# A change to a kernel

A Trainium2 kernel in raw Bass. Each change is traced through the code before it is run; then its result is given, and at the end why.

## The inputs

From the reference program:

~~~python
kernel_name = 'mk_vit_tower_postln_d1_tok_img1024_r4_00a3bc'
~~~

The reference program's inputs, by name, type and shape:

~~~text
x: float32 [64, 3, 96, 96]
L0_tok_W: float32 [256, 768]
L0_tok_b: float32 [256]
L0_tok_cls_token: float32 [1, 1, 256]
L0_tok_pos_embed: float32 [1, 37, 256]
L0_attn_Wq: float32 [256, 1024]
L0_attn_Wkv: float32 [256, 2048]
L0_attn_Wout: float32 [1024, 256]
L0_attn_b_out: float32 [256]
L0_attn_pos_emb: float32 [64, 64]
L0_ffn_router_w: float32 [256, 8]
L0_ffn_gate_w: float32 [8, 256, 256]
L0_ffn_up_w: float32 [8, 256, 256]
L0_ffn_down_w: float32 [8, 256, 256]
L0_ffn_shared_gate_w: float32 [256, 512]
L0_ffn_shared_up_w: float32 [256, 512]
L0_ffn_shared_down_w: float32 [512, 256]
~~~

## The kernel

This version passes the check below. Parts that the changes do not touch are left out, as marked.

~~~python
from contextlib import ExitStack
import concourse.bass as bass
from concourse import mybir
ALU = mybir.AluOpType
ACT = mybir.ActivationFunctionType
F32 = mybir.dt.float32
I16 = mybir.dt.int16
I32 = mybir.dt.int32
U32 = mybir.dt.uint32
AX_X = mybir.AxisListType.X
def vit_tower(nc, x, tok_w, tok_b, cls_token, pos_embed, wq, wkv, wout, b_out, cope_emb,
              router_w, gate_w, up_w, down_w, sh_gate_w, sh_up_w, sh_down_w, out):
    P = 128
    IMGS, CH, SIDE, _ = x.shape
    EMB, PD = tok_w.shape
    TOK = pos_embed.shape[1]
    PATCH = 16
    NPH = SIDE // PATCH
    KE = EMB // P
    KP = PD // P
    INNER = wq.shape[1]
    DH = cope_emb.shape[0]
    HEADS = INNER // DH
    FT = INNER // P
    NEXP, _, FF = gate_w.shape
    SH = sh_gate_w.shape[1] // FF
    TOPK = 2
    TPG = 3
    ROWS = TPG * TOK
    G = -(-IMGS // TPG)
    XR = TPG * CH * NPH
    NPAT = TPG * NPH * NPH
# ... lines 33 to 40 left out
    TOKENS = G * ROWS
    CAP = -(-G * ROWS // P) * P
    NT = (TOPK * G * ROWS - NEXP) // P + NEXP
# ... lines 44 to 46 left out
    with ExitStack() as ctx:
        def sb(name, shape, dt=F32):
            return ctx.enter_context(nc.sbuf_tensor(name, shape, dt))
        def sem(name):
            return ctx.enter_context(nc.semaphore(name))
        tokT = sb("tokT", [P, KP, EMB])
        wq_sb = sb("wq_sb", [P, KE, INNER])
        wkv_sb = sb("wkv_sb", [P, KE, 2 * INNER])
# ... lines 55 to 63 left out
        cope_nat = sb("cope_nat", [P, DH])
# ... lines 65 to 72 left out
        x_sb = sb("x_sb", [XR, PATCH * SIDE])
        xp_sb = sb("xp_sb", [XR, NPH, PATCH * PATCH])
        patT = sb("patT", [P, 2, NPH, XR])
        hT = sb("hT", [P, KE, TPG, TOK])
        htok = sb("htok", [P, EMB])
        qT = sb("qT", [P, FT, ROWS])
        qBD = sb("qBD", [P, FT, 2, ROWS])
        kT = sb("kT", [P, FT, ROWS])
# ... lines 81 to 116 left out
        topi = sb("topi", [P, 8], U32)
# ... lines 118 to 126 left out
        ids = sb("ids", [P, TOPK], U32)
        rec = sb("rec", [P, REC])
        slotu = sb("slotu", [P, TOPK], U32)
# ... lines 130 to 132 left out
        hidT = sb("hidT", [P, 2, KE, P])
# ... lines 134 to 136 left out
        no_ids = sb("no_ids", [P, SLOTS // P], U32)
        tile_no = sb("tile_no", [P, NT])
        past = sb("past", [P, NT, NEXP])
        cnt = sb("cnt", [P, 3, NEXP])
        tl = sb("tl", [P, 3, NT])
        tile_expert = sb("tile_expert", [P, NT], I32)
# ... lines 143 to 148 stand in the diff
        xg = attn[:].rearrange("p h b j -> p (h b j)")[:, :4 * EMB].rearrange("p (b e) -> p b e", b=4)
        NB = 4
        last_a = wkv_sb[:].rearrange("p k n -> p (k n)")
# ... lines 152 to 154 left out
        recc = wq_sb[:].rearrange("p k n -> p (k n)")[:, :NB * REC].rearrange("p (b e) -> p b e", b=NB)
# ... lines 156 to 161 left out
        ids_d = nc.dram_tensor("ids_d", [SLOTS, 1], U32, kind="Internal").ap()
        y_d = nc.dram_tensor("y_d", [TOPK * TOKENS, EMB], F32, kind="Internal").ap()
        ps_g = ctx.enter_context(nc.psum_tensor("ps_g", [P, 2, 512], F32))
        ps_t = ctx.enter_context(nc.psum_tensor("ps_t", [P, 2, 512], F32))
        ps_e = ctx.enter_context(nc.psum_tensor("ps_e", [P, 2, 512], F32))
        ps_s = ctx.enter_context(nc.psum_tensor("ps_s", [P, 512], F32))
        ps_acc = ctx.enter_context(nc.psum_tensor("ps_acc", [P, 512], F32))
        w_tok = sem("w_tok")
        w_q = sem("w_q")
        w_kv = sem("w_kv")
# ... lines 172 to 184 left out
        hT_ready = sem("hT_ready")
        qk_done = sem("qk_done")
        qk_sb = sem("qk_sb")
# ... lines 188 to 193 left out
        v_ready = sem("v_ready")
        ht_done = sem("ht_done")
        ht_sb = sem("ht_sb")
# ... lines 197 to 206 left out
        res1_done = sem("res1_done")
# ... lines 208 to 223 left out
        sum_read = sem("sum_read")
        rec_ready = sem("rec_ready")
        h1_stored = sem("h1_stored")
        rec_stored = sem("rec_stored")
        ids_stored = sem("ids_stored")
        ids_zeroed = sem("ids_zeroed")
# ... lines 230 to 235 stand in the diff
        tile_xt = sem("tile_xt")
        tile_xt_sb = sem("tile_xt_sb")
        tile_gu = sem("tile_gu")
# ... lines 239 to 244 left out
        tile_stored = [sem(f"tile_stored_{i}") for i in range(4)]
# ... lines 246 to 260 left out
        NFF = SH
        N_CONSTS = 17
        def first(g):
            return isinstance(g, int) and g == 0
# ... lines 265 to 270 left out
        def apart(eng):
            eng.nop(nofuse=True)
        block = ctx.enter_context(nc.Block())
        @block.sync
        def _(sp):
            def load_x(g, row):
                if not first(g):
                    sp.wait_ge(xp_ready, g)
                sp.dma_start(x_sb[:, :], x_rows[bass.ds(row, XR), :]).then_inc(x_in, 16)
            def store_rows(g, row):
                sp.wait_ge(h1_ready, g + 1)
                for j in range(TOPK):
                    sp.dma_start(h1_d[bass.ds(row + j * TOKENS, ROWS), :], h1[:ROWS]).then_inc(h1_stored, 16)
                sp.wait_ge(rec_ready, g + 1)
                sp.dma_start(rec_d[bass.ds(row, ROWS), :], rec[:ROWS]).then_inc(rec_stored, 16)
# ... lines 286 to 290 left out
            for h in range(2):
                sp.dma_start(cope_nat[DH * h:DH * h + DH, :], cope_emb).then_inc(w_small, 16)
            sp.dma_start(wq_sb[:, :, :], wq.rearrange("(t p) n -> p t n", p=P)).then_inc(w_q, 16)
            sp.dma_start(wkv_sb[:, :, :], wkv.rearrange("(t p) n -> p t n", p=P)).then_inc(w_kv, 16)
# ... lines 295 to 297 left out
            for t in range(KE):
                rows = slice(P * t, P * t + P)
                for j, w in enumerate((sh_gate_w, sh_up_w)):
                    sp.dma_start(sgu_sb[:, :, t, j, :], w[rows, :].rearrange("p (s f) -> p s f", f=FF)
                                 ).then_inc(w_ffn, 16)
                for j, w in enumerate((gate_w, up_w)):
# ... lines 304 to 310 left out
            load_x(1, XR)
            with sp.Fori(2, G - 1) as t:
                load_x(t, t * XR)
                store_rows(t - 2, (t - 2) * ROWS)
            load_x(G - 1, (IMGS - TPG) * CH * NPH)
            for g in range(G - 3, G):
                store_rows(g, g * ROWS)
            def load_ids(t, b):
                slot = nc.sync.value_load(tile_slot[0:1, bass.ds(t, 1)], min_val=0, max_val=SLOTS - P)
                sp.dma_start(ids_in[:, b:b + 1], ids_d[bass.ds(slot, P), :]).then_inc(tile_ids[b], 16)
# ... lines 321 to 332 left out
            def load_rec(g, row, b):
                sp.dma_start(recc[:ROWS, b], rec_d[bass.ds(row, ROWS), :]).then_inc(rec_in[b], 16)
                for j in range(TOPK):
                    sp.dma_start(yc[:ROWS, b, j], y_d[bass.ds(row + j * TOKENS, ROWS), :]).then_inc(rec_in[b], 16)
            def store(g, row, b, lo):
                sp.wait_ge(out_ready, g + 1)
                n = (ROWS - lo) // 16 * 16
                sp.dma_start(out_rows[bass.ds(row, n), :], outc[lo:lo + n, b]).then_inc(stored[b], 16)
# ... lines 341 to 343 left out
            for b in range(4):
                sp.wait_ge(tile_stored[b], 16 * -(-(NT - b) // 4))
            for g in range(NB):
                load_rec(g, g * ROWS, g)
            with sp.Fori(0, (G - 2) // NB - 1) as four:
                for b in range(NB):
                    g = four * NB + b
# ... lines 351 to 364 left out
        def _(pool):
            for buf in (qBD, cope_bd, gate):
# ... lines 367 to 377 left out
            for table, pattern, row in ((slot0, [[CAP, NEXP]], 0), (tile_no, [[1, NT]], 0), (idf, [[0, 1]], 1)):
# ... lines 379 to 392 left out
            def regroup(g):
                pool.wait_ge(x_in, g * 16 + 16)
                if not first(g):
                    pool.wait_ge(xt_done, g * 2)
                apart(pool)
                nc.gpsimd.tensor_copy(xp_sb[:, :, :].rearrange("p r (i w) -> p r i w", w=PATCH),
                                      x_sb[:, :].rearrange("p (i r w) -> p r i w", r=NPH, w=PATCH)
                                      ).then_inc(xp_ready, 1)
            def stage1(g):
                pool.wait_ge(ht_sb, g + 1)
                if first(g):
# ... lines 404 to 408 left out
            def scatter(f):
                pool.wait_ge(rec_ready, f + 1)
                apart(pool)
                for j in range(TOPK):
                    nc.gpsimd.indirect_dma_start(
                        ids_d[:, :], bass.IndirectOffsetOnAxis(ap=slotu[:ROWS, j:j + 1], axis=0),
# ... lines 415 to 419 left out
            with pool.Fori(1, G - 1) as t:
# ... lines 421 to 426 left out
            scatter(G - 2)
            norm(G - 1, var1, ve1, rs1, rstd1)
            scatter(G - 1)
# ... lines 430 to 437 stand in the diff
                apart(pool)
# ... lines 439 to 464 stand in the diff
                                        ).then_inc(rstd2, 1)
            with pool.Fori(0, G) as t:
# ... lines 467 to 481 stand in the diff
                pt = patT[:, :, :, :].rearrange("p h c (b k r) -> p h c b k r", b=TPG, k=CH)
                for m in range(KE):
                    for k in range(KP):
# ... lines 485 to 503 stand in the diff
                    for i in range(HB):
                        h = HB * s + i
                        mm = nc.tensor.matmul(banks[:ROWS, i // 4, i % 4 * ROWS:(i % 4 + 1) * ROWS],
                                              qBD[:, h // 2, h % 2], kT[:, h // 2], start=True, stop=True)
                    mm.then_inc(sim_done, 1)
            def cope_and_v(g):
                for f in range(FT):
                    c = f % 4 * 2 * SLP
                    mm = nc.tensor.matmul(ps_e[:ROWS, f // 4, c:c + 2 * SLP], qT[:, f], cope_bd[:, :, :],
                                          start=True, stop=True)
                mm.then_inc(cope_done, 1)
                for s, bank in enumerate([ps_g[:, 0], ps_g[:, 1]]):
                    for k in range(KE):
                        mm = nc.tensor.matmul(bank[:ROWS], hT[:, k],
                                              wkv_sb[:, k, INNER + 512 * s:INNER + 512 * s + 512],
                                              start=(k == 0), stop=(k == KE - 1))
                    mm.then_inc(v_done, 1)
                for k in range(KE):
                    mm = nc.tensor.transpose(ps_t[:ROWS, 1, k * P:(k + 1) * P],
                                             hT[:, k].rearrange("p b t -> p (b t)"), ident[:])
                mm.then_inc(ht_done, 1)
            def attend(g, ahead):
                if ahead is not None:
                    pe.wait_ge(sim_sb, ahead * 2 + 2)
                pe.wait_ge(attn_ready, g + 1)
                for s in range(4):
                    bank = (ps_g[:, s] if s < 2 else ps_t[:, s - 2])
                    for i in range(4):
                        mm = nc.tensor.transpose(bank[:ROWS, i * ROWS:(i + 1) * ROWS], attn[:ROWS, 4 * s + i],
                                                 ident[:ROWS, :ROWS])
                    mm.then_inc(at_done, 1)
                pe.wait_ge(v_ready, g * 2 + 2)
                for odd in range(2):
                    for h in range(odd, HEADS, 2):
# ... lines 538 to 540 left out
                        mm = nc.tensor.matmul(ps_e[odd * DH:odd * DH + DH, f // 4, f % 4 * ROWS:(f % 4 + 1) * ROWS],
                                              v_sb[:ROWS, h * DH:h * DH + DH], attnT[:ROWS, h],
# ... lines 543 to 545 left out
                if first(g):
                    pe.wait_ge(w_o, 32)
                for f in range(FT):
                    if f % 4 == 0:
                        pe.wait_ge(ot_sb, g * 2 + f // 4 + 1)
# ... lines 551 to 560 stand in the diff
                mm.then_inc(h1t_done, 1)
                pe.wait_ge(h1t_sb, f + 1)
                for k in range(KE):
# ... lines 564 to 571 stand in the diff
                                              start=(k == 0), stop=(k == KE - 1))
# ... lines 573 to 586 stand in the diff
                    for k in range(KE):
# ... lines 588 to 593 stand in the diff
                nc.tensor.matmul(ps_s[:ROWS, EMB:EMB + NEXP], ones[:ROWS, :ROWS], earlier[:ROWS],
                                 start=False, stop=True).then_inc(rank_done, 1)
            pe.wait_ge(w_tok, 16)
            pe.wait_ge(consts, N_CONSTS)
            for s, bank in enumerate([ps_g[:, 0], ps_g[:, 1], ps_t[:, 0]]):
                for j in range(2):
                    for m in range(KE):
                        mm = nc.tensor.transpose(bank[:, j * EMB + m * P:j * EMB + m * P + P],
# ... lines 602 to 604 left out
            for m in range(KE):
                mm = nc.tensor.transpose(ps_t[:, 1, m * (TOK + 2):(m + 1) * (TOK + 2)],
                                         pe_nat[:, m * P:(m + 1) * P], ident[:TOK + 2, :TOK + 2])
            mm.then_inc(setup_t, 1)
# ... lines 609 to 627 stand in the diff
            x_banks = [ps_s, ps_acc]
            def transpose_x(t, turn, b):
                pe.wait_ge(tile_x[b], turn * 16 + 16)
                for k in range(KE):
                    mm = nc.tensor.transpose(x_banks[b % 2][:, k * P:(k + 1) * P], xg[:, b, k * P:(k + 1) * P],
                                             ident[:])
                mm.then_inc(tile_xt, 1)
            def expert(t):
                return nc.tensor.value_load(tile_expert[0:1, bass.ds(t, 1)], min_val=0, max_val=NEXP - 1)
            def gate_up_tile(t, i, e):
                pe.wait_ge(tile_xt_sb, t + 1)
                for k in range(KE):
                    mm = nc.tensor.matmul(ps_g[:, i], xgT[:, i, k],
# ... lines 641 to 658 stand in the diff
                                          down_sb[:, bass.ds(e, 1), k].rearrange("p o f -> p (o f)"),
                                          start=(k == 0), stop=(k == KE - 1))
# ... lines 661 to 690 stand in the diff
                    if not first(g):
                        act.wait_ge(logits, g)
                    nc.scalar.copy(split(simS, 0, TOK)[:, 2 * s:2 * s + 2],
                                   banks[:ROWS, :, :4 * ROWS].rearrange("p k (h r) -> p k h r", h=4)[:, :, :, :TOK]
                                   ).then_inc(sim_first, 1)
            def score_tanh(g):
                act.wait_ge(sim_sb, g * 2 + 2)
                nc.scalar.activation(th[:ROWS], simS[:ROWS], ACT.Tanh, scale=0.5 * SCALE).then_inc(tanh_sb, 1)
            def v_and_h(g):
                for s, bank in enumerate([ps_g[:, 0], ps_g[:, 1]]):
                    act.wait_ge(v_done, g * 2 + s + 1)
                    nc.scalar.copy(v_sb[:ROWS, 512 * s:512 * s + 512], bank[:ROWS]).then_inc(v_ready, 1)
                act.wait_ge(ht_done, g + 1)
                if not first(g):
                    act.wait_ge(res1_done, g)
                nc.scalar.copy(htok[:ROWS], ps_t[:ROWS, 1, :EMB]).then_inc(ht_sb, 1)
            def attend(g):
                for s in range(2):
                    act.wait_ge(o_done, g * 2 + s + 1)
                    nc.scalar.copy(oT[:, 4 * s:4 * s + 4],
                                   ps_e[:, s, :4 * ROWS].rearrange("p (f r) -> p f r", f=4)).then_inc(ot_sb, 1)
            def softmax_exp(g):
                act.wait_ge(logits, g + 1)
                nc.scalar.activation(ex[:ROWS], lg[:ROWS], ACT.Exp).then_inc(exp_ready, 1)
            def spread(g):
# ... lines 716 to 722 stand in the diff
                def gate_tanh(i):
                    act.wait_ge(gu_done, f * NFF + i + 1)
                    nc.scalar.activation(thg[:ROWS, i % 2], ps_g[:ROWS, (i + 1) % 2, :FF], ACT.Tanh, scale=0.5
                                         ).then_inc(thg_ready, 1)
                gate_tanh(0)
                act.wait_ge(rlg_ready, f + 1)
# ... lines 729 to 762 stand in the diff
                nc.scalar.copy(xgT[:, i], x_banks[i][:, :EMB].rearrange("p (k r) -> p k r", k=KE)
                               ).then_inc(tile_xt_sb, 1)
# ... lines 765 to 785 stand in the diff
                def __init__(self, sem, per):
                    self.sem, self.per, self.n = sem, per, 0
                def did(self, ins):
# ... lines 789 to 799 left out
            def embed(g):
                dve.wait_ge(emb_done, g + 1)
                for m in range(KE):
                    src = ps_t[:, 0, m * NPAT:(m + 1) * NPAT].rearrange("p (c b r) -> p c b r", c=NPH, b=TPG)
                    dst = hT[:, m, :, 1:].rearrange("p b (r c) -> p c b r", c=NPH)
                    pos = posb[:, m, 1:].rearrange("p (r c) -> p c r", c=NPH).unsqueeze(2).to_broadcast(
                        [P, NPH, TPG, NPH])
                    V.tensor_tensor(dst, src, pos, ALU.add).then_inc(hT_ready, 1)
# ... lines 808 to 810 left out
            def scores(g):
                for s, banks in enumerate([ps_g, ps_t]):
                    dve.wait_ge(sim_first, g * 2 + s + 1)
                    src = banks[:ROWS, :, :4 * ROWS].rearrange("p k (h r) -> p k h r", h=4)
                    dst = split(simS, 0, TOK)[:, 2 * s:2 * s + 2]
                    for b in range(1, TPG):
                        apart(dve)
                        own = own_img[:ROWS, b:b + 1].unsqueeze(2).unsqueeze(3).to_broadcast([ROWS, 2, 4, TOK])
                        ins = V.copy_predicated(dst, own, src[:, :, :, b * TOK:(b + 1) * TOK])
                        if b < TPG - 1:
                            A.did(ins)
                            A.settle(g)
                        else:
                            ins.then_inc(sim_sb, 1)
            def cope(g, part):
                if part == 0:
                    dve.wait_ge(tanh_sb, g + 1)
                    A.did(V.tensor_scalar(gate[:ROWS, :, 1:1 + TOK], th[:ROWS], -0.5, 0.5, ALU.mult, ALU.add))
                if part == 1:
# ... lines 830 to 832 left out
                if part == 2:
# ... lines 834 to 839 left out
                if part == 3:
                    A.settle(g)
                    A.did(V.tensor_scalar(flat(dE), flat(dI), 62, None, ALU.bitwise_and))
                    for n, d in enumerate(SHIFTS):
# ... lines 844 to 848 left out
                if part == 4:
                    dve.wait_ge(cope_done, g + 1)
                    for n, d in enumerate(SHIFTS):
                        A.settle(g)
                        apart(dve)
                        A.did(V.copy_predicated(table[:, :, :, 0:SL - d], halves(bit[:, n], 0, SL - d),
                                                table[:, :, :, d:SL]))
                if part == 5:
# ... lines 857 to 860 left out
                    apart(dve)
                    A.did(V.copy_predicated(halves(nb, 0, TOK), halves(qpos, 0, TOK), table[:, :, :, 2:2 + TOK]))
                    A.did(V.tensor_scalar(flat(q).bitcast(U32), flat(q).bitcast(U32), 0x7FFFFFFF, None,
                                          ALU.bitwise_and))
                if part == 6:
# ... lines 866 to 881 left out
            def attention(g):
                keep = same_img[:ROWS].rearrange("p b j -> p (b j)").unsqueeze(1).to_broadcast([ROWS, 4, ROWS])
                for s in range(4):
                    bank = (ps_g[:, s] if s < 2 else ps_t[:, s - 2])
                    dve.wait_ge(at_done, g * 4 + s + 1)
                    V.tensor_tensor(attnT[:ROWS, 4 * s:4 * s + 4],
                                    bank[:ROWS, :4 * ROWS].rearrange("p (h r) -> p h r", h=4), keep, ALU.mult
                                    ).then_inc(at_sb, 1)
            def softmax_norm(g):
                dve.wait_ge(exp_ready, g + 1)
                S.did(V.tensor_reduce(den[:ROWS], ex[:ROWS], AX_X, ALU.add))
                S.settle(g)
                S.did(V.reciprocal(rden[:ROWS], den[:ROWS]))
                S.settle(g)
                V.tensor_tensor(lg[:ROWS], ex[:ROWS], rden[:ROWS].unsqueeze(2).to_broadcast([ROWS, HEADS, TOK]),
                                ALU.mult).then_inc(weights, 1)
            def norm1(g):
                dve.wait_ge(proj_done, g + 1)
                dve.wait_ge(htok_ready, g + 1)
                V.tensor_tensor(res1[:ROWS], ps_s[:ROWS, :EMB], htok[:ROWS], ALU.add).then_inc(res1_done, 1)
                dve.wait_ge(res1_done, g + 1)
                S.did(V.bn_stats(st1[:ROWS], res1[:ROWS]))
                S.settle(g)
                apart(dve)
                S.did(V.bn_aggr(mv1[:ROWS], st1[:ROWS]))
                S.settle(g)
                V.tensor_scalar(ve1[:ROWS], mv1[:ROWS, 1:2], EPS, None, ALU.add).then_inc(var1, 1)
                if not first(g):
                    dve.wait_ge(h1_stored, g * 16 * TOPK)
                    dve.wait_ge(h1t_done, g)
                dve.wait_ge(rstd1, g + 1)
                V.tensor_scalar(h1[:ROWS], res1[:ROWS], mv1[:ROWS, 0:1], rs1[:ROWS], ALU.subtract, ALU.mult
                                ).then_inc(h1_ready, 1)
                S.end()
            def router(f, part):
                if part == 0:
                    dve.wait_ge(rout_done, f + 1)
                    F.did(V.tensor_reduce(rmax[:ROWS], ps_s[:ROWS, :NEXP], AX_X, ALU.max))
                    F.settle(f)
                    V.tensor_scalar(rlg[:ROWS], ps_s[:ROWS, :NEXP], rmax[:ROWS], None, ALU.subtract
                                    ).then_inc(rlg_ready, 1)
                if part == 1:
# ... lines 924 to 928 left out
                    apart(dve)
                    F.did(V.max(top[:ROWS], rsc[:ROWS]))
                    F.settle(f)
                    apart(dve)
# ... lines 933 to 940 left out
            def hidden_sum(f):
                if not first(f):
# ... lines 943 to 945 left out
                V.tensor_tensor(rec[:ROWS, :EMB], ps_acc[:ROWS, :EMB], h1[:ROWS], ALU.add).then_inc(sum_read, 1)
                F.did(V.tensor_copy(rec[:ROWS, EMB:EMB + TOPK], top[:ROWS, :TOPK]))
            def slots(f):
                dve.wait_ge(rank_done, f + 1)
                F.did(V.tensor_tensor(slot8[:ROWS], ps_s[:ROWS, EMB:EMB + NEXP], slot0[:ROWS], ALU.add))
# ... lines 951 to 962 left out
            def hidden(f, i):
                bank = ps_g[:ROWS, (i + 1) % 2]
                dve.wait_ge(thg_ready, f * NFF + i + 1)
                F.did(V.scalar_tensor_tensor(sg[:ROWS, i % 2], thg[:ROWS, i % 2], 1.0, bank[:, :FF],
                                             ALU.add, ALU.mult))
                F.settle(f)
# ... lines 969 to 984 stand in the diff
            V.tensor_copy(posT[:], ps_t[:, 1, :KE * (TOK + 2)].rearrange("p (m t) -> p m t", m=KE)
                          ).then_inc(tables, 1)
            dve.wait_ge(tables, 1)
            for m in range(KE):
                V.tensor_scalar(posb[:, m, 1:], posT[:, m, 1:TOK], posT[:, m, TOK:TOK + 1], None, ALU.add
                                ).then_inc(tables, 1)
                V.tensor_tensor(hT[:, m, :, 0:1], posT[:, m, 0:1].unsqueeze(1).to_broadcast([P, TPG, 1]),
                                posT[:, m, TOK + 1:].unsqueeze(1).to_broadcast([P, TPG, 1]), ALU.add
                                ).then_inc(tables, 1)
            for h in range(2):
                part = slice(DH * h, DH * h + DH)
                V.tensor_copy(cope_bd[part, h, :SL], cope_nat[part, SL - 1::-1]).then_inc(tables, 1)
            dve.wait_ge(consts, N_CONSTS)
            V.tensor_copy(own_img[:], same_img[:, :, 0]).then_inc(tables, 1)
# ... lines 999 to 1020 stand in the diff
            ffn(G - 1, None)
            W = Steps(dve_tab, 0)
            dve.wait_ge(counted, 1)
            tiles_of, through, one8 = cnt[:, 0], cnt[:, 1], cnt[:, 2]
            W.did(V.tensor_scalar(tiles_of, ps_s[:, EMB:EMB + NEXP], (P - 1) / 2, 1.0 / P, ALU.add, ALU.mult))
# ... lines 1026 to 1031 left out
            by_tile = [P, NT, NEXP]
# ... lines 1033 to 1051 left out
            def hidden_tile(t, i):
                dve.wait_ge(tile_tanh, t + 1)
                V.scalar_tensor_tensor(sg[:, i], thg[:, i], 1.0, ps_g[:, i, :FF], ALU.add, ALU.mult
                                       ).then_inc(dve_tile, 1)
                dve.wait_ge(dve_tile, t + 1)
                V.scalar_tensor_tensor(hid[:, i], sg[:, i], 0.5, ps_g[:, i, FF:], ALU.mult, ALU.mult
                                       ).then_inc(tile_hid, 1)
            def y_tile(t, turn, b):
                if turn is not None:
                    dve.wait_ge(tile_stored[(b + 2) % 4], turn * 16)
# ... lines 1062 to 1067 left out
            with dve.Fori(1, NT // 4) as four:
                for b in range(4):
                    hidden_tile(four * 4 + b + 1, (b + 1) % 2)
                    y_tile(four * 4 + b, four + b // 2, b)
            hidden_tile(NT - 1, 1)
            y_tile(NT - 2, NT // 4, 0)
            y_tile(NT - 1, NT // 4, 1)
            L = Steps(dve_last, 4)
            def add_experts(turn, b):
                g = turn * NB + b
                dve.wait_ge(rec_in[b], (turn + 1) * 16 * (1 + TOPK))
# ... lines 1079 to 1085 left out
                apart(dve)
                L.did(V.bn_stats(stc[:ROWS, b], res))
                L.settle(g)
                apart(dve)
                L.did(V.bn_aggr(mvc[:ROWS, b], stc[:ROWS, b]))
                L.settle(g)
                V.tensor_scalar(vec[:ROWS, bass.ds(g, 1)], mvc[:ROWS, b, 1:2], EPS, None, ALU.add).then_inc(var2, 1)
                L.end()
            def norm2(turn, b):
                g = turn * NB + b
                if not first(turn):
                    dve.wait_ge(stored[b], turn * 32)
                dve.wait_ge(rstd2, g + 1)
                V.tensor_scalar(outc[:ROWS, b], resc[:ROWS, b], mvc[:ROWS, b, 0:1], rsc2[:ROWS, bass.ds(g, 1)],
# ... lines 1100 to 1133 left out
~~~

## The check

Each version is built for the chip and then run in the instruction-level simulator with its race detector on. The run must end, and the outputs must be finite and agree with the reference within bounds. A version can fail by a data race, a semaphore race, a deadlock, NaN or inf, wrong values, a read of memory that it has not written, or a refusal by the build. The simulator fills memory that was never written with NaN and refuses most reads of bytes that still belong to an earlier tile. The race detector takes semaphore waits and drains, with what follows from them, as order. Queue order serves between TensorE's matmuls and transposes, except in the row-tile case below; on another engine it does not order a compute instruction's write after an earlier compute instruction's read, whatever the distance. It also counts as data races, when nothing orders them, two engines on one PSUM bank and 32-partition quadrant, reads included; two matmuls from different row tiles of one tiling mode into one bank and quadrant; and two Pool instructions in which different Q7 cores both read or both write the same 16 partitions, the cores being counted from each operand's start partition. A wait on an engine's compute instruction covers its earlier compute instructions. Most reads of SBUF or PSUM bytes last written under another tensor's name are refused, padding included.

## Change 1, to the kernel above

~~~diff
--- before.py
+++ after.py
@@ -143,6 +143,7 @@
         tile_slot = sb("tile_slot", [P, NT], I32)
         ids_in = sb("ids_in", [P, 4], U32)
         ids_t = sb("ids_t", [P, 4], U32)
+        ids_y = sb("ids_y", [P, 4], U32)
         spare = attnT[:].rearrange("p h r -> p (h r)")
         xgT = spare[:, :4 * P].rearrange("p (i k r) -> p i k r", i=2, k=KE)
         y_sb = spare[:, 4 * P:4 * P + 2 * EMB].rearrange("p (i e) -> p i e", i=2)
@@ -230,6 +231,7 @@
         counted = sem("counted")
         tiles_ready = sem("tiles_ready")
         ids_taken = sem("ids_taken")
+        ids_kept = sem("ids_kept")
         xg_zeroed = sem("xg_zeroed")
         tile_ids = [sem(f"tile_ids_{i}") for i in range(4)]
         tile_x = [sem(f"tile_x_{i}") for i in range(4)]
@@ -430,8 +432,6 @@
             LAST_ID = TOPK * TOKENS - 1
             def gather_x(t, turn, b):
                 pool.wait_ge(tile_ids[b], turn * 16 + 16)
-                if not first(turn):
-                    pool.wait_ge(tile_stored[b], turn * 16)
                 apart(pool)
                 nc.gpsimd.tensor_copy(ids_t[:, b:b + 1], ids_in[:, b:b + 1]).then_inc(ids_taken, 1)
                 pool.wait_ge(ids_taken, t + 1)
@@ -439,26 +439,41 @@
                 nc.gpsimd.indirect_dma_start(xg[:, b], None, h1_d[:, :],
                                              bass.IndirectOffsetOnAxis(ap=ids_t[:, b:b + 1], axis=0),
                                              bounds_check=LAST_ID, oob_is_err=False).then_inc(tile_x[b], 16)
+            def keep_ids(t, turn, b):
+                pool.wait_ge(tile_x[b], turn * 16 + 16)
+                if not first(turn):
+                    pool.wait_ge(tile_stored[b], turn * 16)
+                apart(pool)
+                nc.gpsimd.tensor_copy(ids_y[:, b:b + 1], ids_t[:, b:b + 1]).then_inc(ids_kept, 1)
+                pool.wait_ge(ids_kept, t + 1)
             def scatter_y(t, b):
                 pool.wait_ge(tile_y_sb, t + 1)
                 apart(pool)
-                nc.gpsimd.indirect_dma_start(y_d[:, :], bass.IndirectOffsetOnAxis(ap=ids_t[:, b:b + 1], axis=0),
+                nc.gpsimd.indirect_dma_start(y_d[:, :], bass.IndirectOffsetOnAxis(ap=ids_y[:, b:b + 1], axis=0),
                                              y_sb[:, b % 2], None, bounds_check=LAST_ID, oob_is_err=False
                                              ).then_inc(tile_stored[b], 16)
             pool.wait_ge(h1_stored, 16 * TOPK * G)
             nc.gpsimd.memset(xg[:], 0.0).then_inc(xg_zeroed, 1)
             pool.wait_ge(xg_zeroed, 1)
-            gather_x(0, 0, 0)
-            gather_x(1, 0, 1)
+            for t in range(4):
+                gather_x(t, 0, t)
             for b in range(4):
-                gather_x(b + 2, (b + 2) // 4, (b + 2) % 4)
+                keep_ids(b, 0, b)
+                pool.wait_ge(tile_xt, b + 1)
+                gather_x(b + 4, 1, b)
                 scatter_y(b, b)
-            with pool.Fori(1, NT // 4) as four:
+            with pool.Fori(1, NT // 4 - 1) as four:
                 for b in range(4):
-                    gather_x(four * 4 + b + 2, four + (b + 2) // 4, (b + 2) % 4)
+                    keep_ids(four * 4 + b, four, b)
+                    pool.wait_ge(tile_xt, four * 4 + b + 1)
+                    gather_x(four * 4 + b + 4, four + 1, b)
                     scatter_y(four * 4 + b, b)
-            scatter_y(NT - 2, 0)
-            scatter_y(NT - 1, 1)
+            for t in range(NT - 6, NT):
+                keep_ids(t, t // 4, t % 4)
+                if t + 4 < NT:
+                    pool.wait_ge(tile_xt, t + 1)
+                    gather_x(t + 4, t // 4 + 1, t % 4)
+                scatter_y(t, t % 4)
             def norm_last(g):
                 pool.wait_ge(var2, g + 1)
                 nc.gpsimd.tensor_tensor(rsc2[:ROWS, bass.ds(g, 1)], vec[:ROWS, bass.ds(g, 1)], neg_half[:ROWS], ALU.pow
@@ -467,15 +482,16 @@
                 norm_last(t)
         @block.tensor
         def _(pe):
-            def project(g):
+            def embed(g):
                 if not first(g):
-                    pe.wait_ge(v_ready, g * 2)
-                    pe.wait_ge(ht_sb, g)
+                    pe.wait_ge(res1_done, g)
+                    if not (isinstance(g, int) and g == 1):
+                        pe.wait_ge(sum_read, g - 1)
                 pe.wait_ge(xp_ready, g + 1)
                 apart(pe)
-                for half in range(2):
+                for half, bank in enumerate([ps_s, ps_acc]):
                     for c in range(NPH):
-                        mm = nc.tensor.transpose(ps_g[:, half, c * XR:(c + 1) * XR],
+                        mm = nc.tensor.transpose(bank[:, c * XR:(c + 1) * XR],
                                                  xp_sb[:, c, P * half:P * half + P], ident[:XR, :XR])
                     mm.then_inc(xt_done, 1)
                 pe.wait_ge(xt_sb, g * 2 + 2)
@@ -485,19 +501,23 @@
                         mm = nc.tensor.matmul(ps_t[:, 0, m * NPAT:(m + 1) * NPAT], tokT[:, k, m * P:(m + 1) * P],
                                               pt[:, k % 2, :, :, k // 2, :], start=(k == 0), stop=(k == KP - 1))
                 mm.then_inc(emb_done, 1)
-                pe.wait_ge(hT_ready, (g + 1) * KE)
-                if first(g):
-                    pe.wait_ge(w_q, 16)
-                    pe.wait_ge(w_kv, 16)
-                banks = [ps_t[:, 1], ps_g[:, 0], ps_g[:, 1], ps_t[:, 0]]
-                for s, bank in enumerate(banks):
-                    w = wq_sb if s < 2 else wkv_sb
-                    for f in range(4):
-                        c = (4 * (s % 2) + f) * P
-                        for k in range(KE):
-                            mm = nc.tensor.matmul(bank[:, f * ROWS:(f + 1) * ROWS], w[:, k, c:c + P],
-                                                  hT[:, k], start=(k == 0), stop=(k == KE - 1))
-                    mm.then_inc(qk_done, 1)
+            def qk(g, s):
+                if s == 0:
+                    pe.wait_ge(hT_ready, (g + 1) * KE)
+                    if not first(g):
+                        pe.wait_ge(ht_sb, g)
+                        pe.wait_ge(v_ready, g * 2)
+                    else:
+                        pe.wait_ge(w_q, 16)
+                        pe.wait_ge(w_kv, 16)
+                bank = [ps_t[:, 1], ps_g[:, 0], ps_g[:, 1], ps_t[:, 0]][s]
+                w = wq_sb if s < 2 else wkv_sb
+                for f in range(4):
+                    c = (4 * (s % 2) + f) * P
+                    for k in range(KE):
+                        mm = nc.tensor.matmul(bank[:, f * ROWS:(f + 1) * ROWS], w[:, k, c:c + P],
+                                              hT[:, k], start=(k == 0), stop=(k == KE - 1))
+                mm.then_inc(qk_done, 1)
             def score(g):
                 pe.wait_ge(qk_sb, g * 4 + 4)
                 for s, banks in enumerate([ps_g, ps_t]):
@@ -551,10 +571,9 @@
                     mm = nc.tensor.matmul(ps_s[:ROWS, :EMB], oT[:, f], wout_sb[:, f, :],
                                           start=(f == 0), stop=(f == FT - 1))
                 mm.then_inc(proj_done, 1)
-            def ffn(f, after):
+            def ffn(f, after, ahead):
                 pe.wait_ge(h1_ready, f + 1)
-                if after is not None:
-                    pe.wait_ge(v_ready, after * 2 + 2)
+                pe.wait_ge(v_ready, after * 2 + 2)
                 for k in range(KE):
                     mm = nc.tensor.transpose(ps_g[:, 0, k * ROWS:(k + 1) * ROWS], h1[:ROWS, k * P:(k + 1) * P],
                                              ident[:ROWS, :ROWS])
@@ -564,8 +583,7 @@
                     mm = nc.tensor.matmul(ps_s[:ROWS, :NEXP], h1T[:, k], rw_sb[:, k, :],
                                           start=(k == 0), stop=(k == KE - 1))
                 mm.then_inc(rout_done, 1)
-                if after is not None:
-                    pe.wait_ge(ht_sb, after + 1)
+                pe.wait_ge(ht_sb, after + 1)
                 def gate_up(i):
                     for k in range(KE):
                         mm = nc.tensor.matmul(ps_g[:ROWS, (i + 1) % 2], h1T[:, k], sgu_sb[:, i, k],
@@ -573,14 +591,17 @@
                     mm.then_inc(gu_done, 1)
                 gate_up(0)
                 gate_up(1)
+                if ahead is not None:
+                    qk(ahead, 0)
                 for i in range(NFF):
                     pe.wait_ge(hid_ready, f * NFF + i + 1)
                     for k in range(KE):
-                        mm = nc.tensor.transpose(ps_t[:, i % 2, k * ROWS:(k + 1) * ROWS],
+                        mm = nc.tensor.transpose(ps_t[:, 0, (KE * i + k) * ROWS:(KE * i + k + 1) * ROWS],
                                                  hid[:ROWS, i % 2, k * P:(k + 1) * P], ident[:ROWS, :ROWS])
                     mm.then_inc(hidt_done, 1)
-                    if i + 2 < NFF:
-                        gate_up(i + 2)
+                    if ahead is not None and i == NFF - 1:
+                        qk(ahead, 1)
+                for i in range(NFF):
                     pe.wait_ge(hidt_sb, f * NFF + i + 1)
                     if i == 0:
                         pe.wait_ge(sum_read, f + 1)
@@ -588,6 +609,9 @@
                         mm = nc.tensor.matmul(ps_acc[:ROWS, :EMB], hidT[:, i % 2, k, :ROWS], sdown_sb[:, i * KE + k],
                                               start=(i == 0 and k == 0), stop=(i == NFF - 1 and k == KE - 1))
                 mm.then_inc(ffn_done, 1)
+                if ahead is not None:
+                    qk(ahead, 2)
+                    qk(ahead, 3)
                 pe.wait_ge(chosen_ready, f + 1)
                 nc.tensor.matmul(ps_s[:ROWS, EMB:EMB + NEXP], earlier_than[:ROWS, :ROWS], chosen[:ROWS],
                                  start=True, stop=False)
@@ -609,19 +633,33 @@
             pe.wait_ge(setup_sb, 3)
             pe.wait_ge(tables, 8)
             pe.wait_ge(zeroed, 3)
-            project(0)
+            embed(0)
+            for part in range(4):
+                qk(0, part)
             score(0)
             pe.wait_ge(sim_sb, 2)
             cope_and_v(0)
+            embed(1)
             pe.wait_ge(w_ffn, N_W_FFN)
-            with pe.Fori(1, G) as t:
-                project(t)
+            for part in range(4):
+                qk(1, part)
+            score(1)
+            attend(0, 1)
+            cope_and_v(1)
+            embed(2)
+            with pe.Fori(2, G - 1) as t:
+                ffn(t - 2, t - 1, t)
                 score(t)
                 attend(t - 1, t)
                 cope_and_v(t)
-                ffn(t - 1, t)
+                embed(t + 1)
+            ffn(G - 3, G - 2, G - 1)
+            score(G - 1)
+            attend(G - 2, G - 1)
+            cope_and_v(G - 1)
+            ffn(G - 2, G - 1, None)
             attend(G - 1, None)
-            ffn(G - 1, None)
+            ffn(G - 1, G - 1, None)
             pe.wait_ge(rec_ready, G)
             nc.tensor.matmul(ps_s[:, EMB:EMB + NEXP], ones[:ROWS, :], earlier[:ROWS], start=True, stop=True
                              ).then_inc(counted, 1)
@@ -641,18 +679,17 @@
                                           gu_sb[:, bass.ds(e, 1), k].rearrange("p o j f -> p (o j f)"),
                                           start=(k == 0), stop=(k == KE - 1))
                 mm.then_inc(tile_gu, 1)
-            def tile(turn, b, last):
+            def tile(turn, b, ahead):
                 t, i = turn * 4 + b, b % 2
-                e = expert(t)
-                if not last:
-                    transpose_x(t + 1, turn + (b + 1) // 4, (b + 1) % 4)
                 pe.wait_ge(tile_hid, t + 1)
                 for k in range(KE):
                     mm = nc.tensor.transpose(ps_t[:, i, k * P:(k + 1) * P], hid[:, i, k * P:(k + 1) * P], ident[:])
                 mm.then_inc(tile_hidt, 1)
-                if not last:
-                    e_next = expert(t + 1)
-                    gate_up_tile(t + 1, 1 - i, e_next)
+                if ahead >= 3:
+                    transpose_x(t + 3, turn + (b + 3) // 4, (b + 3) % 4)
+                if ahead >= 2:
+                    gate_up_tile(t + 2, i, expert(t + 2))
+                e = expert(t)
                 pe.wait_ge(tile_hidt_sb, t + 1)
                 for k in range(KE):
                     mm = nc.tensor.matmul(ps_e[:, i, :EMB], hidT[:, i, k],
@@ -661,30 +698,33 @@
                 mm.then_inc(tile_y, 1)
             pe.wait_ge(tiles_ready, 1)
             transpose_x(0, 0, 0)
+            transpose_x(1, 0, 1)
             gate_up_tile(0, 0, expert(0))
-            with pe.Fori(0, NT // 4) as four:
+            transpose_x(2, 0, 2)
+            gate_up_tile(1, 1, expert(1))
+            with pe.Fori(0, NT // 4 - 1) as four:
                 for b in range(4):
-                    tile(four, b, False)
-            tile(NT // 4, 0, False)
-            tile(NT // 4, 1, True)
+                    tile(four, b, 3)
+            for t in range(NT - 6, NT):
+                tile(t // 4, t % 4, min(3, NT - 1 - t))
         @block.scalar
         def _(act):
-            def project(g):
-                for half in range(2):
+            def embed(g):
+                for half, bank in enumerate([ps_s, ps_acc]):
                     act.wait_ge(xt_done, g * 2 + half + 1)
-                    nc.scalar.copy(patT[:, half], ps_g[:, half, :NPH * XR].rearrange("p (c n) -> p c n", n=XR)
+                    nc.scalar.copy(patT[:, half], bank[:, :NPH * XR].rearrange("p (c n) -> p c n", n=XR)
                                    ).then_inc(xt_sb, 1)
-                banks = [ps_t[:, 1], ps_g[:, 0], ps_g[:, 1], ps_t[:, 0]]
-                for s, bank in enumerate(banks):
-                    act.wait_ge(qk_done, g * 4 + s + 1)
-                    src = bank[:, :4 * ROWS].rearrange("p (f r) -> p f r", f=4)
-                    if s < 2:
-                        fs = slice(4 * s, 4 * s + 4)
-                        nc.scalar.copy(qBD[:DH, fs, 0], src[:DH])
-                        nc.scalar.copy(qBD[DH:, fs, 1], src[DH:])
-                        nc.scalar.copy(qT[:, fs], src).then_inc(qk_sb, 1)
-                    else:
-                        nc.scalar.copy(kT[:, 4 * (s - 2):4 * (s - 2) + 4], src).then_inc(qk_sb, 1)
+            def qk(g, s):
+                bank = [ps_t[:, 1], ps_g[:, 0], ps_g[:, 1], ps_t[:, 0]][s]
+                act.wait_ge(qk_done, g * 4 + s + 1)
+                src = bank[:, :4 * ROWS].rearrange("p (f r) -> p f r", f=4)
+                if s < 2:
+                    fs = slice(4 * s, 4 * s + 4)
+                    nc.scalar.copy(qBD[:DH, fs, 0], src[:DH])
+                    nc.scalar.copy(qBD[DH:, fs, 1], src[DH:])
+                    nc.scalar.copy(qT[:, fs], src).then_inc(qk_sb, 1)
+                else:
+                    nc.scalar.copy(kT[:, 4 * (s - 2):4 * (s - 2) + 4], src).then_inc(qk_sb, 1)
             def score(g):
                 for s, banks in enumerate([ps_g, ps_t]):
                     act.wait_ge(sim_done, g * 2 + s + 1)
@@ -716,7 +756,7 @@
                 act.wait_ge(weights, g + 1)
                 nc.scalar.copy(attn[:ROWS], lg[:ROWS].unsqueeze(2).to_broadcast([ROWS, HEADS, TPG, TOK])
                                ).then_inc(attn_ready, 1)
-            def ffn(f):
+            def ffn(f, ahead):
                 act.wait_ge(h1t_done, f + 1)
                 nc.scalar.copy(h1T[:], ps_g[:, 0, :KE * ROWS].rearrange("p (k r) -> p k r", k=KE)
                                ).then_inc(h1t_sb, 1)
@@ -729,34 +769,50 @@
                 nc.scalar.activation(rexp[:ROWS], rlg[:ROWS], ACT.Exp, accum_out=rsum[:ROWS]
                                      ).then_inc(rexp_ready, 1)
                 gate_tanh(1)
+                if ahead is not None:
+                    qk(ahead, 0)
                 for i in range(NFF):
                     act.wait_ge(hidt_done, f * NFF + i + 1)
-                    nc.scalar.copy(hidT[:, i % 2, :, :ROWS], ps_t[:, i % 2, :KE * ROWS].rearrange("p (k r) -> p k r", k=KE)
+                    nc.scalar.copy(hidT[:, i % 2, :, :ROWS],
+                                   ps_t[:, 0, KE * i * ROWS:KE * (i + 1) * ROWS].rearrange("p (k r) -> p k r", k=KE)
                                    ).then_inc(hidt_sb, 1)
-                    if i + 2 < NFF:
-                        gate_tanh(i + 2)
+                if ahead is not None:
+                    for part in range(1, 4):
+                        qk(ahead, part)
             act.wait_ge(setup_t, 3)
             for s, bank in enumerate([ps_g[:, 0], ps_g[:, 1], ps_t[:, 0]]):
                 nc.scalar.copy(tokT[:, 2 * s:2 * s + 2], bank.rearrange("p (j e) -> p j e", j=2)
                                ).then_inc(setup_sb, 1)
             act.wait_ge(zeroed, 3)
-            project(0)
-            score(0)
-            score_tanh(0)
-            v_and_h(0)
-            with act.Fori(1, G) as t:
-                project(t)
+            def middle(t):
                 softmax_exp(t - 1)
                 score(t)
                 spread(t - 1)
                 score_tanh(t)
                 attend(t - 1)
                 v_and_h(t)
-                ffn(t - 1)
+            embed(0)
+            for part in range(4):
+                qk(0, part)
+            score(0)
+            score_tanh(0)
+            v_and_h(0)
+            embed(1)
+            for part in range(4):
+                qk(1, part)
+            middle(1)
+            embed(2)
+            with act.Fori(2, G - 1) as t:
+                ffn(t - 2, t)
+                middle(t)
+                embed(t + 1)
+            ffn(G - 3, G - 1)
+            middle(G - 1)
+            ffn(G - 2, None)
             softmax_exp(G - 1)
             spread(G - 1)
             attend(G - 1)
-            ffn(G - 1)
+            ffn(G - 1, None)
             x_banks = [ps_s, ps_acc]
             def x_in_sbuf(t, i):
                 act.wait_ge(tile_xt, t + 1)
@@ -765,21 +821,25 @@
             def tanh_tile(t, i):
                 act.wait_ge(tile_gu, t + 1)
                 nc.scalar.activation(thg[:, i], ps_g[:, i, :FF], ACT.Tanh, scale=0.5).then_inc(tile_tanh, 1)
-            def tile(t, i, last):
-                if not last:
-                    x_in_sbuf(t + 1, 1 - i)
+            def tile(t, i, ahead):
                 act.wait_ge(tile_hidt, t + 1)
                 nc.scalar.copy(hidT[:, i], ps_t[:, i, :EMB].rearrange("p (k r) -> p k r", k=KE)
                                ).then_inc(tile_hidt_sb, 1)
-                if not last:
-                    tanh_tile(t + 1, 1 - i)
+                if ahead >= 3:
+                    x_in_sbuf(t + 3, 1 - i)
+                if ahead >= 2:
+                    tanh_tile(t + 2, i)
             x_in_sbuf(0, 0)
+            x_in_sbuf(1, 1)
             tanh_tile(0, 0)
-            with act.Fori(0, NT // 2 - 1) as pair:
+            act.wait_ge(tile_gu, 1)
+            x_in_sbuf(2, 0)
+            tanh_tile(1, 1)
+            with act.Fori(0, NT // 2 - 2) as pair:
                 for i in range(2):
-                    tile(pair * 2 + i, i, False)
-            tile(NT - 2, 0, False)
-            tile(NT - 1, 1, True)
+                    tile(pair * 2 + i, i, 3)
+            for t in range(NT - 4, NT):
+                tile(t, t % 2, min(3, NT - 1 - t))
         @block.vector
         def _(dve):
             class Steps:
@@ -969,16 +1029,28 @@
                 V.scalar_tensor_tensor(hid[:ROWS, i % 2], sg[:ROWS, i % 2], 0.5, bank[:, FF:],
                                        ALU.mult, ALU.mult).then_inc(hid_ready, 1)
             def ffn(f, g):
+                def part(n):
+                    if g is not None:
+                        cope(g, n)
+                part(4)
                 router(f, 0)
                 hidden(f, 0)
                 router(f, 1)
                 hidden(f, 1)
+                part(5)
+                part(6)
                 hidden_sum(f)
-                if g is not None:
-                    cope(g, 3)
+                part(7)
                 slots(f)
-                if g is not None:
-                    cope(g, 4)
+            def middle(t):
+                softmax_norm(t - 1)
+                scores(t)
+                cope(t, 0)
+                attention(t - 1)
+                cope(t, 1)
+                cope(t, 2)
+                norm1(t - 1)
+                cope(t, 3)
             dve.nop().then_inc(sum_read, 1)
             dve.wait_ge(setup_t, 4)
             dve.wait_ge(zeroed, 3)
@@ -999,22 +1071,20 @@
             dve.wait_ge(tables, 8)
             embed(0)
             scores(0)
-            for part in range(5):
+            for part in range(4):
                 cope(0, part)
-            with dve.Fori(1, G) as t:
-                embed(t)
-                for part in range(5, 8):
-                    cope(t - 1, part)
-                softmax_norm(t - 1)
-                scores(t)
-                cope(t, 0)
-                attention(t - 1)
-                for part in range(1, 3):
-                    cope(t, part)
-                norm1(t - 1)
-                ffn(t - 1, t)
-            for part in range(5, 8):
-                cope(G - 1, part)
+            embed(1)
+            for part in range(4, 8):
+                cope(0, part)
+            middle(1)
+            embed(2)
+            with dve.Fori(2, G - 1) as t:
+                ffn(t - 2, t - 1)
+                middle(t)
+                embed(t + 1)
+            ffn(G - 3, G - 2)
+            middle(G - 1)
+            ffn(G - 2, G - 1)
             softmax_norm(G - 1)
             attention(G - 1)
             norm1(G - 1)
~~~

### Trace

1. The hunks in order.
 - SBUF: `ids_y` [P, 4] U32, 16 bytes per partition. Semaphore: `ids_kept`.
 - Pool: `gather_x` loses its `tile_stored` wait. New `keep_ids` copies `ids_t` to `ids_y`, `scatter_y` takes its offsets from `ids_y`, and the gathers run four tiles ahead behind `tile_xt`.
 - TensorE front: `project` becomes `embed` (transposes into ps_s and ps_acc, not ps_g) and `qk(g, s)`. `embed` waits on `res1_done` and `sum_read`.
 - TensorE `ffn`: takes `ahead`, weaves in `qk`, and puts both hid transposes in ps_t bank 0.
 - TensorE main: `embed` moves one group ahead, and `ffn` runs two groups behind.
 - TensorE tiles: the pipeline deepens to x at t+3 and gate/up at t+2.
 - ScalarE: the matching `embed`, `qk`, `ffn`, `middle` and tile order.
 - VectorE: `ffn`, `middle` and the main order, with `cope` parts redistributed.

2. `ids_y`: who writes it first? `keep_ids(b, 0, b)` copies from `ids_t[:, b]` and waits `ids_kept >= b + 1` before `scatter_y(b, b)`. The copy also waits for `tile_x[b]`, so the gather has finished reading `ids_t` before the next `gather_x` overwrites it. On a second turn, `tile_stored[b] >= turn*16` precedes the rewrite of `ids_y`. The removed wait has therefore moved to the buffer that the scatter now reads.

3. Gather buffers: is xg[:, b] overwritten before it is transposed? `gather_x(b + 4, 1, b)` follows `pool.wait_ge(tile_xt, b + 1)`. Tile 0 needs `tile_xt` 1, tile 3 needs 4, and a middle trip needs four*4+b+1, each being that tile's own transpose. This closes.

4. Tile tails. The old tail calls fix NT = 4q + 2. The TensorE loop covers 4(q-1) = NT-6 tiles, and the tail runs the last six. ScalarE covers 2(NT/2-2) = NT-4 tiles and then four. In the last tiles `ahead` is 3, 2, 1, 0, so no transpose or gate/up is issued for a tile at or past NT. The counts agree.

5. Start of the main part on TensorE. The order is now
 `embed(0)`, `qk(0, 0..3)`, `score(0)`, `cope_and_v(0)`, `embed(1)`, `qk(1, ..)`, `score(1)`, `attend(0, 1)`.
 `embed(0)` skips the guarded waits, since `first(0)` holds, so its transposes into ps_s and ps_acc can start after `xp_ready` 1. ScalarE copies those banks to `patT`, `emb_done` follows, and VectorE `embed(0)` produces hT. Group 0 passes.

6. `embed(1)` on TensorE. `first(1)` is false, so it executes
 `pe.wait_ge(res1_done, g)` with g = 1.
 The inner guard skips `sum_read` only. Which instruction raises `res1_done` to 1? The printed producer is in VectorE's `norm1(g)`:
 `V.tensor_tensor(res1[:ROWS], ps_s[:ROWS, :EMB], htok[:ROWS], ALU.add).then_inc(res1_done, 1)`.
 It gives one increment per group, so a value of 1 means that `norm1(0)` has done its add.

7. What must precede that add? `norm1(0)` starts with `dve.wait_ge(proj_done, g + 1)`, that is, `proj_done >= 1`. Its producer is `mm.then_inc(proj_done, 1)` at the end of TensorE's `attend`. `attend(0, 1)` stands after `embed(1)`, `qk(1, ..)` and `score(1)` in the same instruction stream. The wait in `embed(1)` therefore blocks the stream that has to issue the projection matmul it depends on.

8. Could VectorE reach the increment another way? After `cope(0, 0..3)` it runs `embed(1)`, whose first line is `dve.wait_ge(emb_done, 2)`. The second `emb_done` comes from TensorE's `embed(1)`, after the blocked wait. `norm1(0)` is inside `middle(1)`, later still. VectorE thus closes a second cycle with TensorE.

9. Could `res1_done` carry an initial increment in a left-out line, as `sum_read` does through `dve.nop().then_inc(sum_read, 1)`? Two printed lines speak against it. `norm1` itself does `dve.wait_ge(res1_done, g + 1)` right after the add, to order `bn_stats` behind its write of res1. With a credit of one, that wait would be met before the add completed. The Trainium skill states that the pipeline drain does not make a same-engine read-after-write safe, so the passing version needs the exact count. ScalarE's `v_and_h` also skips its `res1_done` wait for the first group and waits for g afterwards, which is the convention of a semaphore starting at 0.

10. Does the count fit in the loop? For t = 2, `embed(3)` would wait `res1_done >= 3`, while only `norm1(0)` and `norm1(1)` belong to work issued by then. `attend(2, 3)` is in the next trip. The same excess of one appears in a middle trip: `embed(t + 1)` asks for t + 1, but `attend(t - 1, t)` supports only t. By contrast `sum_read >= g - 1` at g = t + 1 asks for t, which the initial nop plus `hidden_sum(0..t-2)` supplies. That one is reachable.

11. Other engines at the stall. ScalarE finishes `v_and_h(0)` and then waits in its `embed(1)` for `xt_done >= 3`, which needs TensorE. Pool can do `regroup(1)`, but it does not increment `res1_done` in any printed line. Nothing breaks the circle.

12. Remaining places, briefly. Moving both hid transposes into ps_t bank 0 gives disjoint columns KE*i*ROWS onward. Transposes do not accumulate, so their flags do no harm. The first `qk(ahead, 1)` goes to ps_g bank 0 only after the last `hid_ready`, which follows VectorE's reads of both ps_g banks. ScalarE's tile prologue orders gate/up 0 before it reuses x bank 0 through `act.wait_ge(tile_gu, 1)`, which protects xgT[:, 0].

13. Weighing. The tile pipeline and the ids buffers close by explicit waits. The wait in `embed(1)` cannot be met on any schedule: TensorE waits for VectorE's `norm1(0)`, which needs TensorE's later `attend(0, 1)` and also sits behind VectorE's own wait for `emb_done` 2. It is met in the second group, before any of the reworked loops begin. The forecast is a deadlock.

Verdict before the run: it deadlocks (chance of passing: 3 in 100).

### Result

The version deadlocked.

~~~text
DeadlockException: Deadlock detected!
simulate(): machine quiescent with 19 timeline(s) still parked — deadlock:
  core 0 I-1027: parked on SemWait { wait: SyncWait { sync_type: semaphore, id: 138, ant_name: Some("res1_done"), wait_mode: sem_ge_imm, wait_value: Some(1), wait_reg: None }, receive_overhead_ns: 12 }
  core 0 I-2301: parked on SemWait { wait: SyncWait { sync_type: semaphore, id: 113, ant_name: Some("xt_done"), wait_mode: sem_ge_imm, wait_value: Some(3), wait_reg: None }, receive_overhead_ns: 8 }
  core 0 I-2627: parked on SemWait { wait: SyncWait { sync_type: semaphore, id: 115, ant_name: Some("emb_done"), wait_mode: sem_ge_imm, wait_value: Some(2), wait_reg: None }, receive_overhead_ns: 7 }
[cut]
~~~

## Trying a fix

Steps 6, 7 and 10 found it: `res1_done` 1 parks TensorE, `xt_done` 3 ScalarE and `emb_done` 2 VectorE. Separately, in `ffn`, the transpose for `i = 1` writes ps_t bank 0 unordered against ScalarE's copy for `i = 0`; a wait for both transposes must order them.

~~~diff
--- before.py
+++ after.py
@@ -484,8 +484,7 @@
         def _(pe):
             def embed(g):
-                if not first(g):
-                    pe.wait_ge(res1_done, g)
-                    if not (isinstance(g, int) and g == 1):
-                        pe.wait_ge(sum_read, g - 1)
+                if not (isinstance(g, int) and g <= 1):
+                    pe.wait_ge(res1_done, g - 1)
+                    pe.wait_ge(sum_read, g - 1)
                 pe.wait_ge(xp_ready, g + 1)
                 apart(pe)
@@ -773,5 +772,5 @@
                     qk(ahead, 0)
                 for i in range(NFF):
-                    act.wait_ge(hidt_done, f * NFF + i + 1)
+                    act.wait_ge(hidt_done, f * NFF + NFF)
                     nc.scalar.copy(hidT[:, i % 2, :, :ROWS],
                                    ps_t[:, 0, KE * i * ROWS:KE * (i + 1) * ROWS].rearrange("p (k r) -> p k r", k=KE)
~~~

`embed(t + 1)` now asks `res1_done` for t, which `norm1(t - 1)` supplies after `attend(t - 1, t)`, and that add is the last read of ps_s. `embed(1)` needs neither wait. ScalarE issues both tanh steps before it waits for both hid transposes, so no new cycle closes. The remaining risk is a second fault in the left-out Pool order or in a count that the deadlock hid; it looks moderate. Chance of passing: 82 in 100.

The patched version passed the check.

The run confirms that counts of `g - 1` from the third group on, and no wait in `embed(1)`, let the program end with right values and no reported race; it was not run on a chip. The patch cures the deadlock. The `hidt_done` hunk, which no run tested alone, gives up the overlap of ScalarE's first hid copy with TensorE's second transposes. A free bank for those transposes would keep it, but `ps_t[:, 1]` is not free there: with `ahead` set it takes the output of `qk(ahead, 0)`.

## Why change 1 failed

The deciding rule is in the code: an engine executes its stream in order, and a semaphore wait holds until the count arrives. Before the change `project(g)` transposed into `ps_g`, and its waits on earlier groups, `v_ready` and `ht_sb`, were only for work already issued. For `embed(1)`, `ps_s` and `ps_acc` are already free, since `pe.wait_ge(xt_sb, g * 2 + 2)` in `embed(0)` covers ScalarE's reads. A chip would hang too: the Trainium skill's hang page names an unsatisfiable set of semaphore waits as a usual cause.

The trace in hindsight. The forecast was right for the right cause; steps 6 to 8 decided it. Step 12 is right that the transposes' flags do no harm, but it passes the merged bank too soon: disjoint columns in `ps_t` bank 0 are not enough. In the failing version the second hid transpose waits for `hid_ready`, not `hidt_sb`, so it can write while ScalarE copies the first from that bank. The Trainium skill's PSUM page makes that a collision even at different addresses, and the check counts it as a data race. No run showed it, because the deadlock comes first and the patched version mends both at once. The old kernel used `ps_t[:, i % 2]`, two banks; the patched version keeps one bank and makes ScalarE wait for both transposes. Step 9 argued around left-out lines; the `res1_done` wait in the message settles that no initial credit exists.

To carry over. When a stage is issued ahead of the stage that used to precede it, recompute each wait value from the increments that can arrive without any later instruction of the waiting stream. When two buffers are merged into one PSUM bank, look for the wait between one engine's write and another's read there.
